# A change to a kernel

A Trainium2 kernel in raw Bass. Each change is traced through the code before it is run; then its result is given, and at the end why.

## The inputs

From the reference program:

~~~python
kernel_name = 'mk_adj_preln_d1_adj_r2_ff9b28'
_drawn_inputs = setup_inputs
def setup_inputs(seed: int=0):
    np.random.seed(seed)
    _w = jnp.asarray
    def _rec_inputs():
        import jax
        import jax.numpy as jnp
        _gk = jax.random.key(seed)
        x = -0.0005963 + 1.001 * jax.random.normal(jax.random.fold_in(_gk, 1), (2048, 256), jnp.float32)
        _w = (1.0 + jnp.arange(2048, dtype=jnp.float32)) ** (-0.5)
        _w = _w / _w.mean()
        _pij = jnp.clip(0.0078125 * _w[:, None] * _w[None, :], 0.0, 1.0)
        _a = jax.random.uniform(jax.random.fold_in(_gk, 2), (2048, 2048)) < _pij
        _af = _a.astype(jnp.float32)
        adj = _af
        return (x, adj)
    x, adj = _rec_inputs()
    def _L0_gnn_setup():
        import jax, jax.numpy as jnp
        import numpy as np
        N = 3072
        D_IN = 256
        D_OUT = 256
        DENSITY = 0.005
        key = jax.random.key(seed)
        ks = jax.random.split(key, 12)
        x = jax.random.normal(ks[0], (N, D_IN), dtype=jnp.float32)
        adj_a = (jax.random.uniform(ks[1], (N, N)) < DENSITY).astype(jnp.float32)
        adj_b = (jax.random.uniform(ks[2], (N, N)) < DENSITY).astype(jnp.float32)
        W_sa = jax.random.normal(ks[3], (D_IN, D_OUT), dtype=jnp.float32) * (1.414 / np.sqrt(D_IN + D_OUT))
        a_sa = jax.random.normal(ks[4], (1, 2 * D_OUT), dtype=jnp.float32) * (1.414 / np.sqrt(1 + 2 * D_OUT))
        stdv = 1.0 / np.sqrt(D_OUT)
        W_gcnb = jax.random.uniform(ks[5], (D_IN, D_OUT), minval=-stdv, maxval=stdv, dtype=jnp.float32)
        b_gcnb = jax.random.uniform(ks[6], (D_OUT,), minval=-stdv, maxval=stdv, dtype=jnp.float32)
        s = 1.0 / np.sqrt(2 * D_IN)
        Wa = jax.random.uniform(ks[7], (1, 2 * D_IN), minval=-s, maxval=s, dtype=jnp.float32)
        ba = jax.random.uniform(ks[8], (1,), minval=-s, maxval=s, dtype=jnp.float32)
        Wb = jax.random.uniform(ks[9], (1, 2 * D_IN), minval=-s, maxval=s, dtype=jnp.float32)
        bb = jax.random.uniform(ks[10], (1,), minval=-s, maxval=s, dtype=jnp.float32)
        return {'x': x, 'adj_a': adj_a, 'adj_b': adj_b, 'W_sa': W_sa, 'a_sa': a_sa, 'W_gcnb': W_gcnb, 'b_gcnb': b_gcnb, 'Wa': Wa, 'ba': ba, 'Wb': Wb, 'bb': bb}
    _L0_gnn_all = _L0_gnn_setup()
    _L0_gnn_in = {k: v for k, v in _L0_gnn_all.items() if k in ('W_sa', 'a_sa', 'W_gcnb', 'b_gcnb', 'Wa', 'ba', 'Wb', 'bb')}
    del _L0_gnn_all
    return {'x': x, 'adj': adj, 'L0_gnn_W_sa': _L0_gnn_in['W_sa'], 'L0_gnn_a_sa': _L0_gnn_in['a_sa'], 'L0_gnn_W_gcnb': _L0_gnn_in['W_gcnb'], 'L0_gnn_b_gcnb': _L0_gnn_in['b_gcnb'], 'L0_gnn_Wa': _L0_gnn_in['Wa'], 'L0_gnn_ba': _L0_gnn_in['ba'], 'L0_gnn_Wb': _L0_gnn_in['Wb'], 'L0_gnn_bb': _L0_gnn_in['bb']}
def setup_inputs(seed=0):
    import zlib
    import numpy as np
    out = dict(_drawn_inputs(seed))
    spreads = {}
    factors = {'L0_gnn_W_sa': 2.942, 'L0_gnn_a_sa': 8.0, 'L0_gnn_b_gcnb': 23.426, 'L0_gnn_Wa': 4.262}
    for name, (base, spread) in spreads.items():
        noise = np.random.default_rng([zlib.crc32(name.encode()), seed]).standard_normal(out[name].shape)
        drawn = base * np.exp(spread * noise) if base else spread * noise
        out[name] = jnp.asarray(drawn.astype(out[name].dtype))
    for name, factor in factors.items():
        out[name] = (out[name] * factor).astype(out[name].dtype)
    return out
~~~

## The kernel

This version passes the check below. Parts that the changes do not touch are left out, as marked.

~~~python
from contextlib import ExitStack
import math
import concourse.bass as bass
from concourse import mybir
F32 = mybir.dt.float32
F16 = mybir.dt.float16
ALU = mybir.AluOpType
ACT = mybir.ActivationFunctionType
P = 128
N = 2048
D = 256
NT = N // P
KT = D // P
GT = 4
NG = NT // GT
CW = 512
NC = N // CW
# ... lines 18 to 20 left out
ZRING = 3
LAG = 2
ESLOT = 12
ADJ = 3
AGG = 3
BANK = 512
H_SCALE = 2.0 ** 8
W_SCALE = 2.0 ** 5
PROD = H_SCALE * W_SCALE
MV_SCALE = 2.0 ** 4
E_SCALE = 2.0 ** 15
FAR = 60000.0
LN_EPS = 1e-5
SUM_EPS = 1e-5
SLOPE = 0.01
SL, SR, CA, CB = range(4)
# ... lines 37 to 64 stand in the diff
        var_s = sb("var_s", [P, NT], F32)
        neg_mean = sb("neg_mean", [P, NT], F32)
        rstd = sb("rstd", [P, NT], F32)
        shift = sb("shift", [P, NT], F32)
        nat_hi = sb("nat_hi", [P, NT, D], F16)
        nat_lo = sb("nat_lo", [P, NT, D], F16)
# ... lines 71 to 77 stand in the diff
        eps_col = sb("eps_col", [P, NT], F32)
        gate_c = sb("gate_c", [P, NT, 2], F32)
        sl_row = sb("sl_row", [P, N], F32)
# ... lines 81 to 92 stand in the diff
        gate_t = sb("gate_t", [P, 2, 2, 2], F32)
        gate_b = sb("gate_b", [P, 2, 2], F32)
        den = sb("den", [P, 2, 2], F32)
        rden = sb("rden", [P, 2, 2], F32)
        weight_a = sb("weight_a", [P, 2, 2], F32)
        part_b = sb("part_b", [P, 2, D], F32)
# ... lines 99 to 115 stand in the diff
        rstd_ready = sem("rstd_ready")
        norm_ready = sem("norm_ready")
        h0_done = sem("h0_done")
        nat_high = sem("nat_high")
        nat_ready = sem("nat_ready")
        turned = sem("turned")
        h0t_high = sem("h0t_high")
        h0t_ready = sem("h0t_ready")
        wide_product = sem("wide_product")
        exs_ready = sem("exs_ready")
        factors_done = sem("factors_done")
        scales_ready = sem("scales_ready")
        mv_high = sem("mv_high")
        mv_ready = sem("mv_ready")
        column_done = sem("column_done")
        column_high = sem("column_high")
        narrow_ready = sem("narrow_ready")
        sl_turned = sem("sl_turned")
        sl_ready = sem("sl_ready")
# ... lines 135 to 145 left out
        gate_arg = sem("gate_arg")
        b_read = sem("b_read")
        gate_tanh = sem("gate_tanh")
        gate_b_done = sem("gate_b_done")
        b_gated = sem("b_gated")
        a_done = sem("a_done")
        den_done = sem("den_done")
        rden_done = sem("rden_done")
        weight_done = sem("weight_done")
        a_read = sem("a_read")
        tanh_done = sem("tanh_done")
        res_ready = sem("res_ready")
        wt_sb = c_sb[:, C_WT:C_END].rearrange("p (k d) -> p k d", k=KT)
# ... lines 159 to 169 stand in the diff
            sp.wait_ge(res_ready, NPAIR)
            sp.dma_start(out[:, NT - 2, :], res[:, 1, 0, :]).then_inc(res_free[1], 16)
            for k, cols in enumerate(last_halves):
                sp.wait_ge(res_ready, NPAIR + 1 + k)
                sp.dma_start(out[:, NT - 1, cols], res[:, 1, 1, cols]).then_inc(res_free[1], 16)
            sp.wait_ge(res_free[0], 16 * (NPAIR // 2))
            sp.wait_ge(res_free[1], 16 * (NPAIR // 2 + 2))
        @block.gpsimd
        def _(pool):
# ... lines 179 to 224 stand in the diff
            load_adj(7)
# ... lines 226 to 264 stand in the diff
                    act.wait_ge(post_product, 2 * (c - AGG) + 2)
                bank = B_BANKS[c]
                act.activation(agg_hi[:, c % AGG, :, :], ps[:, bank:bank + 2, :], ACT.Copy, scale=1.0 / H_SCALE)\
                    .then_inc(agg_high, 1)
            def act_exp(n):
                act.wait_ge(z_done, n + 1)
                act.activation(z[:, n % ZRING, :, :], z[:, n % ZRING, :, :], ACT.Exp, bias=log_e[:, 0:1],
                               scale=SLOPE - 1.0).then_inc(exp_done, 1)
# ... lines 273 to 285 stand in the diff
                if p >= 2:
                    act.wait_ge(weight_done, p - 1)
                act.activation(gate_t[:, p % 2, :, :], gate_in[:, p % 2, :, :], ACT.Tanh, scale=0.5).then_inc(gate_tanh, 1)
            def gated(p):
                act.wait_ge(b_read, p + 1)
                act.wait_ge(gate_b_done, p + 1)
                if p >= 2:
                    act.wait_ge(a_read, p - 1)
                for q in range(2):
                    ins = act.activation(gated_b[:, p % 2, q, :], part_b[:, q, :], ACT.Copy, scale=gate_b[:, p % 2, q:q + 1])
                ins.then_inc(b_gated, 1)
# ... lines 297 to 339 stand in the diff
                    agg_highs(1)
                    half_added(3)
                if n == 10:
                    agg_highs(2)
                    gates(0)
                if n == 11:
                    gated(0)
                if n == 13:
                    gates(1)
                if n == 14:
                    gated(1)
                    squashed(0, 0)
                if n == 16:
                    squashed(1, 1)
                if n == 19:
                    agg_highs(3)
# ... lines 356 to 364 left out
                if 4 * p + 10 >= NE:
                    gates(p)
                if 4 * p + 11 >= NE:
                    gated(p)
                if 4 * p + 14 >= NE:
                    squashed(p, p)
            gates(6)
            gated(6)
            squashed(6, 6)
            gates(7)
            gated(7)
            squashed(7, 7, slice(0, 1))
            for k, cols in enumerate(last_halves):
# ... lines 378 to 421 stand in the diff
                dve.wait_ge(agg_high, c + 1)
                bank = B_BANKS[c]
                dve.scalar_tensor_tensor(out=agg_lo[:, c % AGG, :, :], in0=ps[:, bank:bank + 2, :], scalar=1.0 / H_SCALE,
                                         in1=agg_hi[:, c % AGG, :, :], op0=ALU.mult, op1=ALU.subtract).then_inc(agg_ready, 1)
            def dve_far(n):
                c, j = n // JP, 2 * (n % JP)
                dve.wait_ge(adj_landed[piece_of(c, j)], 16)
                if n >= 2:
                    dve.wait_ge(z_done, n - 1)
                dve.tensor_scalar(far[:, n % 2, :, :], adj16[:, c % ADJ, j:j + 2, :], -FAR, FAR, ALU.mult, ALU.add)\
                    .then_inc(far_ready, 1)
            def dve_z(n):
                c, j = n // JP, 2 * (n % JP)
                if j == 0:
                    dve.wait_ge(sl_ready, c + 1)
                if n >= ZRING:
                    dve.wait_ge(e_ready, n - ZRING + 1)
                dve.wait_ge(far_ready, n + 1)
                for u in range(2):
                    ins = dve.scalar_tensor_tensor(out=z[:, n % ZRING, u, :], in0=sl_row[:, c * CW:(c + 1) * CW],
                                                   scalar=exs[:, j + u, SR:SR + 1], in1=far[:, n % 2, u, :],
                                                   op0=ALU.add, op1=ALU.max)
                ins.then_inc(z_done, 1)
            def dve_low(n):
                dve.wait_ge(e_high, n + 1)
                s = 2 * (n % ESLOT)
                dve.tensor_tensor(e_lo[:, s:s + 2, :], z[:, n % ZRING, :, :], e_hi[:, s:s + 2, :], ALU.subtract)\
                    .then_inc(e_ready, 1)
            def b_parts(p):
                dve.wait_ge(post_product, p + 1)
                if p == 0:
                    dve.wait_ge(narrow_ready, 2)
                if p >= 2:
                    dve.wait_ge(gate_tanh, p - 1)
                dve.scalar_tensor_tensor(out=gate_in[:, p % 2, :, :], in0=ps[:, 6:8, D:D + 2], scalar=1.0 / W_SCALE,
# ... lines 457 to 463 stand in the diff
                dve.wait_ge(gate_tanh, p + 1)
                if p >= 2:
                    dve.wait_ge(b_gated, p - 1)
                dve.tensor_scalar(gate_b[:, p % 2, :], gate_t[:, p % 2, :, 1], 1.0, None, ALU.add).then_inc(gate_b_done, 1)
            def a_weights(p, n, done, q=slice(0, 2)):
                s = p % 2
                ts = slice(2 * p + q.start, 2 * p + q.stop)
                banks = slice(2 * s + q.start, 2 * s + q.stop)
                dve.wait_ge(a_done, done)
                dve.tensor_tensor(den[:, s, q], ps[:, banks, D], eps_col[:, ts], ALU.add).then_inc(den_done, 1)
                dve.wait_ge(den_done, n + 1)
                dve.reciprocal(rden[:, s, q], den[:, s, q]).then_inc(rden_done, 1)
                dve.wait_ge(rden_done, n + 1)
                dve.scalar_tensor_tensor(out=weight_a[:, s, q], in0=gate_t[:, s, q, 0], scalar=1.0, in1=rden[:, s, q],
                                         op0=ALU.add, op1=ALU.mult).then_inc(weight_done, 1)
            def logits(p, n, q=range(2)):
# ... lines 480 to 484 left out
                for qq in q:
                    ins = dve.scalar_tensor_tensor(out=logit[:, s, qq, :], in0=ps[:, 2 * s + qq, 0:D],
                                                   scalar=weight_a[:, s, qq:qq + 1], in1=gated_b[:, s, qq, :],
                                                   op0=ALU.mult, op1=ALU.add)
                ins.then_inc(a_read, 1)
            def results(p, n, q=slice(0, 2), cols=slice(0, D)):
                s = p % 2
                dve.wait_ge(tanh_done, n + 1)
                if p >= 2:
                    dve.wait_ge(res_free[s], 16 * (p // 2))
                if p == 0:
                    dve.wait_ge(xh_ready, NG)
                ts = slice(2 * p + q.start, 2 * p + q.stop)
                dve.scalar_tensor_tensor(out=res[:, s, q, cols], in0=logit[:, s, q, cols], scalar=0.5, in1=x_sb[:, ts, cols],
                                         op0=ALU.mult, op1=ALU.add).then_inc(res_ready, 1)
            def a_side(p):
                a_weights(p, p, p + 1)
# ... lines 502 to 530 stand in the diff
                    dve_far(n + 1)
                dve_z(n)
                if n >= LAG:
                    dve_low(n - LAG)
                if n == 2:
                    agg_lows(0)
                if n == 7:
                    agg_lows(1)
                if n == 10:
                    b_parts(0)
                    agg_lows(2)
                if n == 11:
                    b_gates(0)
# ... lines 544 to 580 left out
            b_gates(7)
            a_weights(7, 7, 8, slice(0, 1))
            logits(7, 7, range(1))
            results(7, 7, slice(0, 1))
            a_weights(7, 8, 9, slice(1, 2))
            for k, cols in enumerate(last_halves):
                dve.wait_ge(weight_done, 9)
                dve.wait_ge(a_done, 9 + k)
                dve.scalar_tensor_tensor(out=logit[:, 1, 1, cols], in0=ps[:, last_banks[k], cols],
                                         scalar=weight_a[:, 1, 1:2], in1=gated_b[:, 1, 1, cols],
                                         op0=ALU.mult, op1=ALU.add).then_inc(a_read, 1)
                results(7, 8 + k, slice(1, 2), cols)
        @block.tensor
# ... lines 594 to 632 stand in the diff
                    pe.wait_ge(mv_ready, NT)
                if j0 == 0 and c >= 2:
# ... lines 635 to 642 stand in the diff
                                            adj16[:, c % ADJ, j, :], start=(j == 0 and h == 0), stop=(j == NT - 1 and h == 1))
                if j1 == NT:
                    ins.then_inc(b_done, 1)
# ... lines 646 to 652 stand in the diff
                    pe.wait_ge(agg_ready, c + 1)
# ... lines 654 to 660 stand in the diff
                s = (2 * (c * JP + j // 2)) % (2 * ESLOT) + j % 2
                i1 = slice(tile * P, (tile + 1) * P)
                pe.matmul(ps[:, bank, cols], e_hi[:, s, i1], mv_lo[:, j, cols], start=(j == 0), stop=False)
                pe.matmul(ps[:, bank, cols], e_hi[:, s, i1], mv_hi[:, j, cols], start=False, stop=False)
                return pe.matmul(ps[:, bank, cols], e_lo[:, s, i1], mv_hi[:, j, cols], start=False, stop=(j == NT - 1))
            def a_pair(p):
                c, pr = p // 2, p % 2
                if p == 0:
                    pe.wait_ge(sl_ready, NG)
                    pe.wait_ge(narrow_ready, 1)
                    pe.wait_ge(mv_ready, NT)
                if p >= 2:
                    pe.wait_ge(a_read, p - 1)
                for j in range(NT):
                    if j % 2 == 0 and pr == 0:
                        pe.wait_ge(e_ready, c * JP + j // 2 + 1)
                    for q in range(2):
                        ins = a_products(2 * (p % 2) + q, c, j, 2 * pr + q)
                    if j == NT - 1:
                        ins.then_inc(a_done, 1)
                    elif j % 2 == 1 and pr == 1:
                        ins.then_inc(e_used, 1)
                    if j == NT // 2:
                        post(p)
            def last_pair():
                p, c = NPAIR - 1, NC - 1
                pe.wait_ge(a_read, p - 1)
                for j in range(NT):
                    ins = a_products(2, c, j, 2)
                    if j == NT // 2:
                        post(p)
                ins.then_inc(a_done, 1)
                for k, cols in enumerate(last_halves):
                    if k == 1:
                        pe.wait_ge(a_read, p)
                    width = D // 2 + (1 if k == 0 else 0)
# ... lines 697 to 702 stand in the diff
                    ins = pe.matmul(wl_bank[:, k, :], wt_sb[:, m, k * P:(k + 1) * P],
                                    c_sb[:, C_AVEC + 2 * m:C_AVEC + 2 * m + 2], start=(m == 0), stop=(m == KT - 1))
# ... lines 705 to 726 stand in the diff
            b_products(3, 0, 16)
            for p in range(2, NPAIR - 1):
                a_pair(p)
            last_pair()
def kernel(x, adj, L0_gnn_W_sa, L0_gnn_a_sa, L0_gnn_W_gcnb, L0_gnn_b_gcnb, L0_gnn_Wa, L0_gnn_ba, L0_gnn_Wb, L0_gnn_bb):
    import numpy as np
    import concourse.bacc as bacc
    from concourse.bass_utils import run_bass_kernel_spmd
    x, adj, w_sa, a_sa, w_g, b_g, w_a, b_a, w_b, b_b = (np.asarray(a) for a in (
        x, adj, L0_gnn_W_sa, L0_gnn_a_sa, L0_gnn_W_gcnb, L0_gnn_b_gcnb, L0_gnn_Wa, L0_gnn_ba, L0_gnn_Wb, L0_gnn_bb))
# ... lines 737 to 750 stand in the diff
    out = nc.dram_tensor("out", (P, NT, D), F32, kind="ExternalOutput").ap()
    build(nc, *args, out)
    got = run_bass_kernel_spmd(nc, [arrays], core_ids=[0])
    return np.asarray(got.results[0]["out"]).transpose(1, 0, 2).reshape(N, D)
~~~

## The check

Each version is built for the chip and then run in the instruction-level simulator with its race detector on. The run must end, and the outputs must be finite and agree with the reference within bounds. A version can fail by a data race, a semaphore race, a deadlock, NaN or inf, wrong values, a read of memory that it has not written, or a refusal by the build. The simulator fills memory that was never written with NaN and refuses most reads of bytes that still belong to an earlier tile. The race detector takes semaphore waits and drains, with what follows from them, as order. Queue order serves between TensorE's matmuls and transposes, except in the row-tile case below; on another engine it does not order a compute instruction's write after an earlier compute instruction's read, whatever the distance. It also counts as data races, when nothing orders them, two engines on one PSUM bank and 32-partition quadrant, reads included; two matmuls from different row tiles of one tiling mode into one bank and quadrant; and two Pool instructions in which different Q7 cores both read or both write the same 16 partitions, the cores being counted from each operand's start partition. A wait on an engine's compute instruction covers its earlier compute instructions. Most reads of SBUF or PSUM bytes last written under another tensor's name are refused, padding included.

## Change 1, to the kernel above

~~~diff
--- before.py
+++ after.py
@@ -37,28 +37,39 @@
 NX = 4
 WA = D + NX
 WG = D + 2
-C_AVEC, C_BAB, C_BIAS = 0, 4, 6
-C_WT = C_BIAS + D
+C_AVEC, C_WT = 0, 4
 C_END = C_WT + KT * D
-WIDE_BANKS = (2, 3, 6, 7)
+R_BAB, R_BIAS = 0, 2
+R_END = R_BIAS + D
+NU = NT // 2
+WARM = 16
+X_PARTS = ((0, 2), (2, 4), (4, 8), (8, 12), (12, 16))
+WIDE_BANKS = (2, 6)
 B_BANKS = (4, 6, 4, 4)
 ADJ_PIECES = ((0, 0, 4), (0, 4, 8), (0, 8, 16), (1, 0, 8), (1, 8, 16), (2, 0, 8), (2, 8, 16), (3, 0, 8), (3, 8, 16))
+def x_part(u):
+    return next(i for i, (lo, hi) in enumerate(X_PARTS) if lo <= 2 * u < hi)
 def piece_of(c, j):
     return next(i for i, (pc, lo, hi) in enumerate(ADJ_PIECES) if pc == c and lo <= j < hi)
-def build(nc, x, adj_t, weights, consts, out):
+def build(nc, x, adj_t, w_wide, w_post, consts, rows, out):
     with ExitStack() as ctx:
         def sb(name, shape, dt):
             return ctx.enter_context(nc.sbuf_tensor(name, shape, dt))
         def sem(name):
             return ctx.enter_context(nc.semaphore(name))
         ps = ctx.enter_context(nc.psum_tensor("ps", [P, 8, BANK], F32))
-        w_sb = sb("w_sb", [P, KT, WA + WG], F32)
+        wa_sb = sb("wa_sb", [P, KT, WA], F32)
+        wg_sb = sb("wg_sb", [P, KT, WG], F32)
         c_sb = sb("c_sb", [P, C_END], F32)
-        w_hi = sb("w_hi", [P, KT, WA + WG], F16)
-        w_lo = sb("w_lo", [P, KT, WA + WG], F16)
+        r_sb = sb("r_sb", [P, R_END], F32)
+        wa_hi = sb("wa_hi", [P, KT, WA], F16)
+        wa_lo = sb("wa_lo", [P, KT, WA], F16)
+        wg_hi = sb("wg_hi", [P, KT, WG], F16)
+        wg_lo = sb("wg_lo", [P, KT, WG], F16)
         ident = sb("ident", [P, P], F32)
         log_e = sb("log_e", [P, 1], F32)
-        power = sb("power", [P, GT], F32)
+        log_s = sb("log_s", [P, 1], F32)
+        power = sb("power", [P, 2], F32)
         x_sb = sb("x_sb", [P, NT, D], F32)
         stats = sb("stats", [P, NT, 6], F32)
         mean_var = sb("mean_var", [P, NT, 2], F32)
@@ -71,7 +82,6 @@
         mv_hi = sb("mv_hi", [P, NT, D + 2], F16)
         mv_lo = sb("mv_lo", [P, NT, D + 2], F16)
         exs = sb("exs", [P, NT, NX], F32)
-        factor_r = sb("factor_r", [P, NT], F32)
         factor_l = sb("factor_l", [P, NT], F32)
         scale_a = sb("scale_a", [P, NT], F32)
         column = sb("column", [P, NT], F32)
@@ -81,12 +91,11 @@
         adj16 = sb("adj16", [P, ADJ, NT, CW], F16)
         e_hi = sb("e_hi", [P, 2 * ESLOT, CW], F16)
         e_lo = sb("e_lo", [P, 2 * ESLOT, CW], F16)
-        scratch = sb("scratch", [P, 4096], F32)
-        h0 = scratch[:, 0:2048].rearrange("p (s t d) -> p s t d", s=2, t=GT)
-        h0t_hi = scratch[:, 2048:3072].bitcast(F16).rearrange("p (s k n) -> p s k n", s=2, k=KT)
-        h0t_lo = scratch[:, 3072:4096].bitcast(F16).rearrange("p (s k n) -> p s k n", s=2, k=KT)
-        z = scratch[:, 0:ZRING * 2 * CW].rearrange("p (s u n) -> p s u n", s=ZRING, u=2)
-        far = scratch[:, ZRING * 2 * CW:4096].bitcast(F16).rearrange("p (s u n) -> p s u n", s=2, u=2)
+        h0t_hi = e_hi[:, 16:24, :].rearrange("p (k s) n -> p k (s n)", k=KT)
+        h0t_lo = e_lo[:, 16:24, :].rearrange("p (k s) n -> p k (s n)", k=KT)
+        zeros = e_hi[:, 0, :]
+        z = sb("z", [P, ZRING, 2, CW], F32)
+        far = sb("far", [P, 2, 2, CW], F16)
         agg_hi = sb("agg_hi", [P, AGG, KT, CW], F16)
         agg_lo = sb("agg_lo", [P, AGG, KT, CW], F16)
         gate_in = sb("gate_in", [P, 2, 2, 2], F32)
@@ -99,17 +108,23 @@
         gated_b = sb("gated_b", [P, 2, 2, D], F32)
         logit = sb("logit", [P, 2, 2, D], F32)
         res = sb("res", [P, 2, 2, D], F32)
-        x_landed = [sem(f"x_landed{g}") for g in range(NG)]
+        x_landed = [sem(f"x_landed{i}") for i in range(len(X_PARTS))]
+        x_back = [sem(f"x_back{g}") for g in range(NG)]
         c_landed = sem("c_landed")
-        w_landed = sem("w_landed")
+        wa_landed = sem("wa_landed")
+        wg_landed = sem("wg_landed")
+        rows_landed = sem("rows_landed")
         adj_landed = [sem(f"adj_landed{i}") for i in range(len(ADJ_PIECES))]
         res_free = [sem(f"res_free{s}") for s in range(2)]
         ident_ready = sem("ident_ready")
         consts_ready = sem("consts_ready")
         wl_product = sem("wl_product")
         wl_ready = sem("wl_ready")
-        w_high = sem("w_high")
-        w_ready = sem("w_ready")
+        zeros_ready = sem("zeros_ready")
+        wa_high = sem("wa_high")
+        wa_ready = sem("wa_ready")
+        wg_high = sem("wg_high")
+        wg_ready = sem("wg_ready")
         stats_done = sem("stats_done")
         moments_done = sem("moments_done")
         var_ready = sem("var_ready")
@@ -159,11 +174,27 @@
         wl_bank = ps[:, 7, 0:2 * KT].rearrange("p (k n) -> p k n", k=KT)
         last_halves = (slice(D // 2, D), slice(0, D // 2))
         last_banks = (3, 1)
+        def turn_bank(u):
+            return ps[:, u % 2, :].rearrange("p (k n) -> p k n", k=KT)
         block = ctx.enter_context(nc.Block())
         @block.sync
         def _(sp):
+            def load_x(i):
+                lo, hi = X_PARTS[i]
+                sp.dma_start(x_sb[:, lo:hi, :], x[:, lo:hi, :]).then_inc(x_landed[i], 16)
+            load_x(0)
+            load_x(1)
+            sp.dma_start(c_sb[:, :], consts).then_inc(c_landed, 16)
+            sp.dma_start(wa_sb[:, :, :], w_wide).then_inc(wa_landed, 16)
+            for i in range(2, len(X_PARTS)):
+                load_x(i)
+            sp.dma_start(wg_sb[:, :, :], w_post).then_inc(wg_landed, 16)
+            sp.dma_start(r_sb[:, :], rows).then_inc(rows_landed, 16)
+            sp.wait_ge(turned, NU)
+            sp.wait_ge(nat_ready, NU)
             for g in range(NG):
-                sp.dma_start(x_sb[:, g * GT:(g + 1) * GT, :], x[:, g * GT:(g + 1) * GT, :]).then_inc(x_landed[g], 16)
+                ts = slice(g * GT, (g + 1) * GT)
+                sp.dma_start(x_sb[:, ts, :], x[:, ts, :]).then_inc(x_back[g], 16)
             for p in range(NPAIR - 1):
                 sp.wait_ge(res_ready, p + 1)
                 sp.dma_start(out[:, 2 * p:2 * p + 2, :], res[:, p % 2, :, :]).then_inc(res_free[p % 2], 16)
@@ -179,46 +210,44 @@
             def load_adj(i):
                 c, lo, hi = ADJ_PIECES[i]
                 pool.dma_start(adj16[:, c % ADJ, lo:hi, :], adj_t[c, :, lo:hi, :]).then_inc(adj_landed[i], 16)
-            def norms(g):
-                ts = slice(g * GT, (g + 1) * GT)
-                pool.wait_ge(var_ready, g + 1)
+            def norms(u):
+                ts = slice(2 * u, 2 * u + 2)
+                pool.wait_ge(var_ready, u + 1)
                 pool.tensor_tensor(rstd[:, ts], var_s[:, ts], power[:, :], ALU.pow).then_inc(rstd_ready, 1)
-                pool.wait_ge(rstd_ready, g + 1)
+                pool.wait_ge(rstd_ready, u + 1)
                 pool.tensor_tensor(shift[:, ts], neg_mean[:, ts], rstd[:, ts], ALU.mult).then_inc(norm_ready, 1)
-            def scales(g):
-                ts = slice(g * GT, (g + 1) * GT)
-                pool.wait_ge(factors_done, g + 1)
-                pool.tensor_scalar(scale_a[:, ts], factor_r[:, ts], MV_SCALE / PROD, None, ALU.mult).then_inc(scales_ready, 1)
             pool.memset(power[:, :], -0.5).then_inc(ident_ready, 1)
             pool.memset(ident[:, :], 0.0).then_inc(ident_ready, 1)
             pool.wait_ge(ident_ready, 2)
             pool.affine_select(out=ident[:, :], in_=ident[:, :], compare_op=ALU.not_equal, fill=1.0,
                                base=0, pattern=[[-1, P]], channel_multiplier=1).then_inc(ident_ready, 1)
-            pool.wait_ge(x_landed[1], 16)
+            pool.wait_ge(x_landed[0], 16)
             load_adj(0)
             norms(0)
+            norms(1)
             load_adj(1)
-            norms(1)
+            norms(2)
+            norms(3)
             load_adj(2)
+            norms(4)
             load_adj(3)
-            norms(2)
+            norms(5)
             load_adj(4)
-            scales(0)
-            norms(3)
-            scales(1)
+            norms(6)
+            norms(7)
             load_adj(5)
             load_adj(6)
-            scales(2)
-            scales(3)
-            pool.tensor_scalar(column[:, :], factor_r[:, :], MV_SCALE, None, ALU.mult).then_inc(column_done, 1)
+            pool.wait_ge(scales_ready, NU)
+            pool.tensor_scalar(column[:, :], scale_a[:, :], PROD, None, ALU.mult).then_inc(column_done, 1)
             pool.wait_ge(column_done, 1)
             pool.tensor_copy(mv_hi[:, :, D], column[:, :]).then_inc(column_high, 1)
             pool.wait_ge(column_high, 1)
             pool.tensor_tensor(mv_lo[:, :, D], column[:, :], mv_hi[:, :, D], ALU.subtract).then_inc(narrow_ready, 1)
+            pool.wait_ge(factors_done, 1)
             pool.tensor_scalar(eps_col[:, :], factor_l[:, :], SUM_EPS * E_SCALE * MV_SCALE, None, ALU.mult)
-            pool.wait_ge(exs_ready, 2 * NG)
+            pool.wait_ge(rows_landed, 16)
             for m in range(2):
-                ins = pool.tensor_scalar(gate_c[:, :, m], exs[:, :, CA + m], c_sb[:, C_BAB + m:C_BAB + m + 1], None, ALU.add)
+                ins = pool.tensor_scalar(gate_c[:, :, m], exs[:, :, CA + m], r_sb[:, R_BAB + m:R_BAB + m + 1], None, ALU.add)
             ins.then_inc(narrow_ready, 1)
             pool.wait_ge(b_done, 1)
             pool.wait_ge(far_ready, JP)
@@ -226,39 +255,30 @@
             load_adj(8)
         @block.scalar
         def _(act):
-            act.dma_start(c_sb[:, :], consts).then_inc(c_landed, 16)
-            act.wait_ge(x_landed[0], 16)
-            act.dma_start(w_sb[:, :, :], weights).then_inc(w_landed, 16)
-            def h0_tiles(g):
-                act.wait_ge(norm_ready, g + 1)
-                if g >= 2:
-                    act.wait_ge(turned, g - 1)
-                    act.wait_ge(nat_ready, g - 1)
-                for t in range(g * GT, (g + 1) * GT):
-                    act.activation(h0[:, g % 2, t % GT, :], x_sb[:, t, :], ACT.Relu, bias=shift[:, t:t + 1],
+            def h0_tiles(u):
+                act.wait_ge(norm_ready, u + 1)
+                for t in range(2 * u, 2 * u + 2):
+                    act.activation(x_sb[:, t, :], x_sb[:, t, :], ACT.Relu, bias=shift[:, t:t + 1],
                                    scale=rstd[:, t:t + 1]).then_inc(h0_done, 1)
-            def nat_highs(g):
-                act.wait_ge(h0_done, (g + 1) * GT)
-                act.activation(nat_hi[:, g * GT:(g + 1) * GT, :], h0[:, g % 2, :, :], ACT.Copy).then_inc(nat_high, 1)
-            def h0t_highs(g):
-                act.wait_ge(turned, g + 1)
-                if g >= 2:
-                    act.wait_ge(wide_product, (g - 1) * GT)
-                for k in range(KT):
-                    act.activation(h0t_hi[:, g % 2, k, :], ps[:, k, :], ACT.Copy).then_inc(h0t_high, 1)
-            def factors(g):
-                ts = slice(g * GT, (g + 1) * GT)
-                act.wait_ge(exs_ready, 2 * g + 2)
-                act.activation(factor_r[:, ts], exs[:, ts, SR], ACT.Exp, scale=-SLOPE)
-                act.activation(factor_l[:, ts], exs[:, ts, SL], ACT.Exp, scale=SLOPE).then_inc(factors_done, 1)
-            def mv_highs(g):
-                act.wait_ge(scales_ready, g + 1)
-                for t in range(g * GT, (g + 1) * GT):
-                    act.activation(mv_hi[:, t, 0:D], ps[:, WIDE_BANKS[t % GT], 0:D], ACT.Copy,
+            def nat_highs(u):
+                ts = slice(2 * u, 2 * u + 2)
+                act.wait_ge(h0_done, 2 * u + 2)
+                act.activation(nat_hi[:, ts, :], x_sb[:, ts, :], ACT.Copy).then_inc(nat_high, 1)
+            def h0t_highs(u):
+                act.wait_ge(turned, u + 1)
+                act.activation(h0t_hi[:, :, 2 * u * P:(2 * u + 2) * P], turn_bank(u),
+                               ACT.Copy).then_inc(h0t_high, 1)
+            def mv_highs(u):
+                act.wait_ge(exs_ready, u + 1)
+                act.activation(scale_a[:, 2 * u:2 * u + 2], exs[:, 2 * u:2 * u + 2, SR], ACT.Exp, bias=log_s[:, 0:1],
+                               scale=-SLOPE).then_inc(scales_ready, 1)
+                act.wait_ge(scales_ready, u + 1)
+                for t in range(2 * u, 2 * u + 2):
+                    act.activation(mv_hi[:, t, 0:D], ps[:, WIDE_BANKS[u % 2] + t % 2, 0:D], ACT.Copy,
                                    scale=scale_a[:, t:t + 1]).then_inc(mv_high, 1)
-            def sl_rows(g):
-                act.wait_ge(sl_turned, g + 1)
-                act.activation(sl_row[:, g * CW:(g + 1) * CW], ps[:, 0, :], ACT.Copy).then_inc(sl_ready, 1)
+            def sl_rows(c):
+                act.wait_ge(sl_turned, c + 1)
+                act.activation(sl_row[:, c * CW:(c + 1) * CW], ps[:, c % 2, :], ACT.Copy).then_inc(sl_ready, 1)
             def agg_highs(c):
                 act.wait_ge(b_done, c + 1)
                 if c >= AGG:
@@ -273,13 +293,14 @@
             def act_high(n):
                 if n >= ESLOT:
                     act.wait_ge(e_used, n - ESLOT + 1)
+                elif n == 8:
+                    act.wait_ge(wide_product, NT)
                 act.wait_ge(exp_done, n + 1)
                 s = 2 * (n % ESLOT)
                 act.activation(e_hi[:, s:s + 2, :], z[:, n % ZRING, :, :], ACT.Copy).then_inc(e_high, 1)
             def half_added(g):
                 xs = x_sb[:, g * GT:(g + 1) * GT, :]
-                act.wait_ge(h0_done, NT)
-                act.wait_ge(moments_done, NT)
+                act.wait_ge(x_back[g], 16)
                 act.activation(xs, xs, ACT.Copy, bias=0.5).then_inc(xh_ready, 1)
             def gates(p):
                 act.wait_ge(gate_arg, p + 1)
@@ -297,43 +318,36 @@
             def squashed(p, n, q=slice(0, 2), cols=slice(0, D)):
                 act.wait_ge(a_read, n + 1)
                 act.activation(logit[:, p % 2, q, cols], logit[:, p % 2, q, cols], ACT.Tanh, scale=0.25).then_inc(tanh_done, 1)
+            act.wait_ge(wl_product, 1)
+            act.wait_ge(wa_landed, 16)
+            act.activation(wa_sb[:, :, D:D + 2], wl_bank, ACT.Copy).then_inc(wl_ready, 1)
             h0_tiles(0)
-            act.wait_ge(wl_product, 1)
-            act.wait_ge(w_landed, 16)
-            act.activation(w_sb[:, :, D:D + 2], wl_bank, ACT.Copy).then_inc(wl_ready, 1)
-            act.wait_ge(wl_ready, 1)
-            act.activation(w_hi[:, :, 0:WA], w_sb[:, :, 0:WA], ACT.Copy, scale=W_SCALE).then_inc(w_high, 1)
             h0t_highs(0)
+            h0_tiles(1)
             nat_highs(0)
-            h0_tiles(1)
-            h0t_highs(1)
-            nat_highs(1)
-            factors(0)
-            h0_tiles(2)
-            mv_highs(0)
+            act.wait_ge(consts_ready, 1)
+            for u in range(NU):
+                if u + 1 < NU:
+                    h0t_highs(u + 1)
+                if u + 2 < NU:
+                    h0_tiles(u + 2)
+                if u + 1 < NU:
+                    nat_highs(u + 1)
+                mv_highs(u)
+            act.activation(factor_l[:, :], exs[:, :, SL], ACT.Exp, scale=SLOPE).then_inc(factors_done, 1)
             sl_rows(0)
-            h0t_highs(2)
-            nat_highs(2)
-            factors(1)
-            h0_tiles(3)
-            mv_highs(1)
             sl_rows(1)
-            h0t_highs(3)
-            nat_highs(3)
-            factors(2)
-            mv_highs(2)
-            act.activation(w_hi[:, :, WA:], w_sb[:, :, WA:], ACT.Copy, scale=W_SCALE).then_inc(w_high, 1)
-            factors(3)
-            sl_rows(2)
-            mv_highs(3)
-            sl_rows(3)
-            act.wait_ge(consts_ready, 1)
+            act.wait_ge(wg_landed, 16)
+            act.activation(wg_hi[:, :, :], wg_sb[:, :, :], ACT.Copy, scale=W_SCALE).then_inc(wg_high, 1)
             for n in range(NE):
                 act_exp(n)
                 if n >= 1:
                     act_high(n - 1)
+                if n == 0:
+                    agg_highs(0)
                 if n == 1:
-                    agg_highs(0)
+                    sl_rows(2)
+                    sl_rows(3)
                 if n in (2, 3, 4):
                     half_added(n - 2)
                 if n == 6:
@@ -378,44 +392,49 @@
                 squashed(7, 8 + k, slice(1, 2), cols)
         @block.vector
         def _(dve):
-            dve.memset(log_e[:, :], math.log(E_SCALE)).then_inc(consts_ready, 1)
-            def moments(g):
-                dve.wait_ge(x_landed[g], 16)
-                for t in range(g * GT, (g + 1) * GT):
+            dve.memset(zeros, 0.0).then_inc(zeros_ready, 1)
+            dve.memset(log_e[:, :], math.log(E_SCALE))
+            dve.memset(log_s[:, :], math.log(MV_SCALE / PROD)).then_inc(consts_ready, 1)
+            def moments(u):
+                dve.wait_ge(x_landed[x_part(u)], 16)
+                for t in range(2 * u, 2 * u + 2):
                     dve.bn_stats(stats[:, t, :], x_sb[:, t, :]).then_inc(stats_done, 1)
-                for t in range(g * GT, (g + 1) * GT):
+                for t in range(2 * u, 2 * u + 2):
                     dve.wait_ge(stats_done, t + 1)
                     dve.bn_aggr(mean_var[:, t, :], stats[:, t, :]).then_inc(moments_done, 1)
-                ts = slice(g * GT, (g + 1) * GT)
-                dve.wait_ge(moments_done, (g + 1) * GT)
+                ts = slice(2 * u, 2 * u + 2)
+                dve.wait_ge(moments_done, 2 * u + 2)
                 dve.tensor_scalar(neg_mean[:, ts], mean_var[:, ts, 0], -1.0, None, ALU.mult)
                 dve.tensor_scalar(var_s[:, ts], mean_var[:, ts, 1], LN_EPS, H_SCALE ** -2, ALU.add, ALU.mult)\
                     .then_inc(var_ready, 1)
-            def w_lows(part):
-                cols = slice(0, WA) if part == 0 else slice(WA, WA + WG)
-                dve.wait_ge(w_high, part + 1)
-                dve.scalar_tensor_tensor(out=w_lo[:, :, cols], in0=w_sb[:, :, cols], scalar=W_SCALE,
-                                         in1=w_hi[:, :, cols], op0=ALU.mult, op1=ALU.subtract).then_inc(w_ready, 1)
-            def h0t_lows(g):
-                for k in range(KT):
-                    dve.wait_ge(h0t_high, g * KT + k + 1)
-                    dve.tensor_tensor(h0t_lo[:, g % 2, k, :], ps[:, k, :], h0t_hi[:, g % 2, k, :], ALU.subtract)\
-                        .then_inc(h0t_ready, 1)
-            def nat_lows(g):
-                dve.wait_ge(nat_high, g + 1)
-                ts = slice(g * GT, (g + 1) * GT)
-                dve.tensor_tensor(nat_lo[:, ts, :], h0[:, g % 2, :, :], nat_hi[:, ts, :], ALU.subtract).then_inc(nat_ready, 1)
-            def narrow_results(g):
-                for h in range(2):
-                    t = g * GT + 2 * h
-                    bank = WIDE_BANKS[2 * h]
-                    dve.wait_ge(wide_product, t + 2)
-                    dve.tensor_scalar(exs[:, t:t + 2, :], ps[:, bank:bank + 2, D:D + NX], 1.0 / PROD, None, ALU.mult)\
-                        .then_inc(exs_ready, 1)
-            def mv_lows(g):
-                for t in range(g * GT, (g + 1) * GT):
+            def w_wide():
+                dve.wait_ge(wl_ready, 1)
+                dve.tensor_scalar(wa_hi[:, :, :], wa_sb[:, :, :], W_SCALE, None, ALU.mult).then_inc(wa_high, 1)
+                dve.wait_ge(wa_high, 1)
+                dve.scalar_tensor_tensor(out=wa_lo[:, :, :], in0=wa_sb[:, :, :], scalar=W_SCALE, in1=wa_hi[:, :, :],
+                                         op0=ALU.mult, op1=ALU.subtract).then_inc(wa_ready, 1)
+            def w_post_low():
+                dve.wait_ge(wg_high, 1)
+                dve.scalar_tensor_tensor(out=wg_lo[:, :, :], in0=wg_sb[:, :, :], scalar=W_SCALE, in1=wg_hi[:, :, :],
+                                         op0=ALU.mult, op1=ALU.subtract).then_inc(wg_ready, 1)
+            def h0t_lows(u):
+                dve.wait_ge(h0t_high, u + 1)
+                cols = slice(2 * u * P, (2 * u + 2) * P)
+                dve.tensor_tensor(h0t_lo[:, :, cols], turn_bank(u), h0t_hi[:, :, cols],
+                                  ALU.subtract).then_inc(h0t_ready, 1)
+            def nat_lows(u):
+                ts = slice(2 * u, 2 * u + 2)
+                dve.wait_ge(nat_high, u + 1)
+                dve.tensor_tensor(nat_lo[:, ts, :], x_sb[:, ts, :], nat_hi[:, ts, :], ALU.subtract).then_inc(nat_ready, 1)
+            def narrow_results(u):
+                bank = WIDE_BANKS[u % 2]
+                dve.wait_ge(wide_product, 2 * u + 2)
+                dve.tensor_scalar(exs[:, 2 * u:2 * u + 2, :], ps[:, bank:bank + 2, D:D + NX], 1.0 / PROD, None, ALU.mult)\
+                    .then_inc(exs_ready, 1)
+            def mv_lows(u):
+                for t in range(2 * u, 2 * u + 2):
                     dve.wait_ge(mv_high, t + 1)
-                    dve.scalar_tensor_tensor(out=mv_lo[:, t, 0:D], in0=ps[:, WIDE_BANKS[t % GT], 0:D],
+                    dve.scalar_tensor_tensor(out=mv_lo[:, t, 0:D], in0=ps[:, WIDE_BANKS[u % 2] + t % 2, 0:D],
                                              scalar=scale_a[:, t:t + 1], in1=mv_hi[:, t, 0:D],
                                              op0=ALU.mult, op1=ALU.subtract).then_inc(mv_ready, 1)
             def agg_lows(c):
@@ -457,7 +476,7 @@
                                          in1=gate_c[:, 2 * p:2 * p + 2, :], op0=ALU.mult, op1=ALU.add).then_inc(gate_arg, 1)
                 if p >= 1:
                     dve.wait_ge(b_gated, p)
-                bias = c_sb[:, C_BIAS:C_BIAS + D].rearrange("p (o d) -> p o d", o=1).broadcast_to([P, 2, D])
+                bias = r_sb[:, R_BIAS:R_BIAS + D].rearrange("p (o d) -> p o d", o=1).broadcast_to([P, 2, D])
                 dve.scalar_tensor_tensor(out=part_b[:, :, :], in0=ps[:, 6:8, 0:D], scalar=1.0 / W_SCALE, in1=bias,
                                          op0=ALU.mult, op1=ALU.add).then_inc(b_read, 1)
             def b_gates(p):
@@ -502,29 +521,20 @@
                 logits(p, p)
             moments(0)
             moments(1)
-            w_lows(0)
+            w_wide()
             h0t_lows(0)
+            moments(2)
             nat_lows(0)
-            moments(2)
-            narrow_results(0)
-            h0t_lows(1)
-            nat_lows(1)
-            mv_lows(0)
-            moments(3)
-            narrow_results(1)
-            h0t_lows(2)
-            nat_lows(2)
-            mv_lows(1)
-            narrow_results(2)
-            h0t_lows(3)
-            nat_lows(3)
-            mv_lows(2)
-            narrow_results(3)
-            w_lows(1)
-            mv_lows(3)
-            dve.wait_ge(h0t_ready, NG * KT)
-            dve.wait_ge(wide_product, NT)
-            dve.wait_ge(exs_ready, 2 * NG)
+            for u in range(NU):
+                if u + 1 < NU:
+                    h0t_lows(u + 1)
+                if u + 3 < NU:
+                    moments(u + 3)
+                narrow_results(u)
+                if u + 1 < NU:
+                    nat_lows(u + 1)
+                mv_lows(u)
+            w_post_low()
             dve_far(0)
             for n in range(NE):
                 if n + 1 < NE:
@@ -594,39 +604,38 @@
         def _(pe):
             three = [(k, a, b) for k in range(KT) for a, b in ((0, 0), (0, 1), (1, 0))]
             h0t = (h0t_hi, h0t_lo)
-            w2 = (w_hi, w_lo)
+            wa2 = (wa_hi, wa_lo)
+            wg2 = (wg_hi, wg_lo)
             nat = (nat_hi, nat_lo)
             agg = (agg_hi, agg_lo)
-            def turn(g):
-                if g >= 1:
-                    pe.wait_ge(h0t_ready, g * KT)
-                if g >= 2:
-                    pe.wait_ge(sl_ready, g - 1)
+            def turn(u):
+                if u >= 2:
+                    pe.wait_ge(h0t_ready, u - 1)
+                for t in range(2 * u, 2 * u + 2):
+                    pe.wait_ge(h0_done, t + 1)
+                    for k in range(KT):
+                        ins = pe.transpose(turn_bank(u)[:, k, t % 2 * P:(t % 2 + 1) * P], x_sb[:, t, k * P:(k + 1) * P], ident[:, :])
+                ins.then_inc(turned, 1)
+            def wide(u):
+                pe.wait_ge(h0t_ready, u + 1)
+                if u == 0:
+                    pe.wait_ge(wa_ready, 1)
+                for t in range(2 * u, 2 * u + 2):
+                    if u >= 2:
+                        pe.wait_ge(mv_ready, t - 3)
+                    for i, (k, a, b) in enumerate(three):
+                        ins = pe.matmul(ps[:, WIDE_BANKS[u % 2] + t % 2, 0:WA], h0t[a][:, k, t * P:(t + 1) * P],
+                                        wa2[b][:, k, :], start=(i == 0), stop=(i == len(three) - 1))
+                    ins.then_inc(wide_product, 1)
+            def sl_rows(c):
+                pe.wait_ge(exs_ready, 2 * c + 2)
+                if c < 2:
+                    pe.wait_ge(h0t_ready, NU)
+                else:
+                    pe.wait_ge(sl_ready, c - 1)
                 for t in range(GT):
-                    pe.wait_ge(h0_done, g * GT + t + 1)
-                    for k in range(KT):
-                        ins = pe.transpose(ps[:, k, t * P:(t + 1) * P], h0[:, g % 2, t, k * P:(k + 1) * P], ident[:, :])
-                ins.then_inc(turned, 1)
-            def wide(g):
-                pe.wait_ge(h0t_ready, (g + 1) * KT)
-                if g == 0:
-                    pe.wait_ge(w_ready, 1)
-                    pe.wait_ge(wl_ready, 1)
-                for t in range(GT):
-                    if g:
-                        pe.wait_ge(mv_ready, g * GT + t - GT + 1)
-                    for i, (k, a, b) in enumerate(three):
-                        ins = pe.matmul(ps[:, WIDE_BANKS[t], 0:WA], h0t[a][:, g % 2, k, t * P:(t + 1) * P],
-                                        w2[b][:, k, 0:WA], start=(i == 0), stop=(i == len(three) - 1))
-                    ins.then_inc(wide_product, 1)
-            def sl_rows(g):
-                pe.wait_ge(exs_ready, 2 * g + 2)
-                pe.wait_ge(h0t_ready, min(g + 2, NG) * KT)
-                if g:
-                    pe.wait_ge(sl_ready, g)
-                for t in range(GT):
-                    ins = pe.transpose(ps[:, 0, t * P:(t + 1) * P],
-                                       exs[:, g * GT + t, SL:SL + 1].broadcast_to([P, P]), ident[:, :])
+                    ins = pe.transpose(ps[:, c % 2, t * P:(t + 1) * P],
+                                       exs[:, c * GT + t, SL:SL + 1].broadcast_to([P, P]), ident[:, :])
                 ins.then_inc(sl_turned, 1)
             def b_products(c, j0, j1):
                 if j0 == 0 and c == 1:
@@ -635,8 +644,8 @@
                     pe.wait_ge(agg_ready, 1 if c == 2 else 3)
                 for j in range(j0, j1):
                     pe.wait_ge(adj_landed[piece_of(c, j)], 16)
-                    if c == 0 and j % GT == 0:
-                        pe.wait_ge(nat_ready, j // GT + 1)
+                    if c == 0:
+                        pe.wait_ge(nat_ready, j // 2 + 1)
                     for k in range(KT):
                         for h in range(2):
                             ins = pe.matmul(ps[:, B_BANKS[c] + k, :], nat[h][:, j, k * P:(k + 1) * P],
@@ -646,7 +655,7 @@
             def post(p):
                 c, pr = p // 2, p % 2
                 if p == 0:
-                    pe.wait_ge(w_ready, 2)
+                    pe.wait_ge(wg_ready, 1)
                     pe.wait_ge(agg_ready, 2)
                 else:
                     pe.wait_ge(b_read, p)
@@ -654,7 +663,7 @@
                 for q in range(2):
                     cols = slice((2 * pr + q) * P, (2 * pr + q + 1) * P)
                     for i, (k, a, b) in enumerate(three):
-                        ins = pe.matmul(ps[:, 6 + q, 0:WG], agg[a][:, c % AGG, k, cols], w2[b][:, k, WA:WA + WG],
+                        ins = pe.matmul(ps[:, 6 + q, 0:WG], agg[a][:, c % AGG, k, cols], wg2[b][:, k, :],
                                         start=(i == 0), stop=(i == len(three) - 1))
                 ins.then_inc(post_product, 1)
             def a_products(bank, c, j, tile, cols=slice(0, D + 1)):
@@ -697,6 +706,9 @@
                     for j in range(NT):
                         ins = a_products(last_banks[k], c, j, 3, slice(cols.start, cols.start + width))
                     ins.then_inc(a_done, 1)
+            pe.wait_ge(zeros_ready, 1)
+            for i in range(WARM):
+                pe.matmul(ps[:, 6, :], zeros[:, 0:P], zeros, start=True, stop=True)
             pe.wait_ge(c_landed, 16)
             for k in range(KT):
                 for m in range(KT):
@@ -705,22 +717,17 @@
             ins.then_inc(wl_product, 1)
             pe.wait_ge(ident_ready, 3)
             turn(0)
-            wide(0)
-            turn(1)
-            b_products(0, 0, 4)
-            wide(1)
+            for u in range(NU):
+                if u + 1 < NU:
+                    turn(u + 1)
+                wide(u)
+                b_products(0, 2 * u, 2 * u + 2)
             sl_rows(0)
-            turn(2)
-            b_products(0, 4, 8)
-            wide(2)
             sl_rows(1)
-            turn(3)
-            b_products(0, 8, 12)
-            wide(3)
+            b_products(1, 0, 8)
             sl_rows(2)
-            b_products(0, 12, 16)
             sl_rows(3)
-            b_products(1, 0, 16)
+            b_products(1, 8, 16)
             b_products(2, 0, 16)
             a_pair(0)
             a_pair(1)
@@ -737,14 +744,15 @@
     left = np.stack([w_a.reshape(2, D)[0], w_b.reshape(2, D)[0]], axis=1)
     right = np.stack([w_a.reshape(2, D)[1], w_b.reshape(2, D)[1]], axis=1)
     room = np.zeros((D, 2), w_sa.dtype)
-    weights = np.concatenate([w_sa, room, right, w_g, left], axis=1).reshape(KT, P, WA + WG).transpose(1, 0, 2)
+    w_wide = np.concatenate([w_sa, room, right], axis=1).reshape(KT, P, WA).transpose(1, 0, 2)
+    w_post = np.concatenate([w_g, left], axis=1).reshape(KT, P, WG).transpose(1, 0, 2)
     wt = w_sa.T.reshape(KT, P, D).transpose(1, 0, 2).reshape(P, KT * D)
     a_vec = a_sa.reshape(2, KT, P).transpose(2, 1, 0).reshape(P, 2 * KT)
-    rows = [np.broadcast_to(v.reshape(1, -1), (P, v.size)) for v in (b_a, b_b, b_g)]
-    consts = np.concatenate([a_vec, *rows, wt], axis=1)
+    rows = np.concatenate([np.broadcast_to(v.reshape(1, -1), (P, v.size)) for v in (b_a, b_b, b_g)], axis=1)
+    consts = np.concatenate([a_vec, wt], axis=1)
     x_l = x.reshape(NT, P, D).transpose(1, 0, 2)
     adj_t = adj.reshape(NC, CW, NT, P).transpose(0, 3, 2, 1)
-    arrays = {"x": x_l, "adj_t": adj_t, "weights": weights, "consts": consts}
+    arrays = {"x": x_l, "adj_t": adj_t, "w_wide": w_wide, "w_post": w_post, "consts": consts, "rows": rows}
     arrays = {f"in_{k}": np.ascontiguousarray(v) for k, v in arrays.items()}
     nc = bacc.Bacc("TRN2", target_bir_lowering=False, num_devices=1)
     args = [nc.dram_tensor(k, v.shape, mybir.dt.from_np(v.dtype), kind="ExternalInput").ap() for k, v in arrays.items()]
~~~

### Trace

1. The diff, hunk by hunk.
   - Constants: `C_AVEC, C_WT = 0, 4`, rows `R_BAB`, `R_BIAS`, units of two tiles (`NU`=8), `X_PARTS`, `WIDE_BANKS = (2, 6)`.
   - Buffers: `w_*` splits into `wa_*` and `wg_*`; `r_sb` and `log_s` are new; `factor_r` and `scratch` go. `h0t_hi/lo` become views of `e_hi/e_lo` slots 16–23, `zeros` is `e_hi` slot 0, and `z` and `far` are tensors of their own.
   - Semaphores: `x_back`, `zeros_ready`, `wa_*`, `wg_*`, `rows_landed`.
   - Sync: all input loads but those of `adj16`, then a reload of `x_sb`.
   - Pool: norms per unit; `column` is built from `scale_a`.
   - ACT: Relu in place in `x_sb`, `scale_a` by Exp with bias, new order.
   - DVE: per-unit loop; three waits before `dve_far(0)` go.
   - PE: warm-up on bank 6, turns in banks 0/1, new order.
   - Host: arrays are split.

2. Space. The old tensors add up, per partition, to x 16384, nat 16384, mv 16512, sl_row 8192, adj16 49152, e 49152, scratch 16384, agg 12288, part_b/gated_b/logit/res 14336, weights 8288, c 3096, ident 512, small ones 1620: 212300 bytes. `z` 12288 plus `far` 4096 equals the old scratch. The weights and constants only split. The rest is −64 −8 +4, so 212232. The Trainium skill gives about 208 KiB usable, 212992 bytes. Rounding each tensor to 32 bytes gives about 212512, which still fits.

3. Views. `e_hi[:, 16:24, :]` with k=2 gives s=4, so 4·512 = 2048 columns per k, one per node. `turn_bank(u)` is [P,2,256], matching `2 * u * P:(2 * u + 2) * P`. The tensor names stay `e_hi` and `e_lo`, so no bytes change name.

4. Are the aliased bytes overwritten early? Pair n uses slots 2n and 2n+1, so slots 16–23 are n=8..11. At n==8, `act.wait_ge(wide_product, NT)` covers every PE read of `h0t`, and PE had waited `h0t_ready`, which covers DVE's reads of `h0t_hi`. DVE writes `e_lo` slot 16 only after `e_high` 9, behind that ACT wait. For slot 0, `act_high(0)` follows `exp_done`, `z_done`, `sl_ready` and `sl_turned`, a later PE instruction than the warm-up matmuls.

5. Warm-up. `zeros` is memset and `pe.wait_ge(zeros_ready, 1)` precedes 16 fp16 matmuls into bank 6, 512 fp32 wide, one whole bank. Nothing else holds bank 6 then. `wl_bank` in bank 7 is read by ACT before `wl_ready`. PE first writes bank 7 again in `wide(1)`, after `wa_ready`, which follows `wl_ready`.

6. In-place Relu. `norm_ready` u+1 follows `var_ready` u+1, which follows `moments_done` 2u+2 and hence the `bn_stats` reads. Pool waits `rstd_ready` before its own read, and `power` is [P,2] like the slices. `nat_highs` waits `h0_done` 2u+2 and PE waits t+1.

7. Reload. Who still reads h0 in `x_sb`? PE (covered by `turned` 8), ACT's copy and DVE's `nat_lows` (covered by `nat_ready` 8). SP waits both before the DMAs. `half_added(g)` waits `x_back[g]` 16, each semaphore having one DMA; the results wait `xh_ready`. The residual therefore reads the original x plus 0.5 as before.

8. Turn banks. `turn(2)` waits `h0t_ready` 1, `turn(7)` waits 6: unit u−2 was read by ACT and then by DVE, which had waited `h0t_high`. ACT and DVE reads of one bank are serial by that wait, and the other bank is PE's.

9. Wide banks. Unit 0 uses 2,3, unit 1 uses 6,7, unit 2 uses 2,3 again. Tile 4 waits `mv_ready` 1, tile 5 waits 2, tile 15 waits 12, each tile t−4 done. `narrow_results` precedes `mv_lows` on DVE, and ACT had waited `exs_ready` before reading. ACT on tile t+1 and DVE on tile t are in different banks. `b_products(0)` keeps banks 4,5.

10. `scale_a`: exp(−SLOPE·sr + log(2^-9)) equals factor·MV_SCALE/PROD, and ACT waits `scales_ready` u+1 before using its own output. `column` = `scale_a`·PROD is factor·MV_SCALE, as before. `log_s` is covered by `consts_ready`, which also covers the earlier `log_e` memset.

11. Removed `exs_ready` waits. Does DVE read `exs` as a pointer scalar too soon in `dve_z(0)`? A same-engine read after write is not safe by issue order, as the Trainium skill's VectorE page says. But `dve_z(0)` waits `sl_ready` 1, and ACT issues `sl_rows(0)` only after `mv_highs(7)` with its `exs_ready` 8 wait. That chain returns to DVE. Pool's `gate_c` follows `scales_ready` 8, behind the same wait. `factor_l` is on ACT after it.

12. Other removed waits. `h0t_ready` and `wide_product` before `dve_far(0)` protected scratch, which no longer exists. DVE's `r_sb` read in `b_parts(0)` follows `narrow_ready` 2, which Pool increments after `rows_landed`.

13. Progress, first trips. PE: turn 0, turn 1, wide 0, b 0–1, turn 2. ACT: tiles 0, high 0, tiles 1, nat 0, high 1, tiles 2, nat 1, mv 0. `wide(0)` needs `h0t_lows(0)` and `w_wide`, both early. `b_products(0,0,2)` needs `nat_lows(0)`, after `moments(2)`, which needs only x part 2. `nat_lows(1)` needs ACT's `h0_tiles(2)`, hence Pool's `norms(2)` from `moments(2)`: done. In a middle trip u=4, PE's `turn(5)` needs `h0_tiles(5)`, issued by ACT in u=3 from `moments(5)`, issued by DVE in u=2. At u=7 no further turn is needed and `mv_lows(7)` brings `mv_ready` to 16.

14. Progress, after the loop. PE's `sl_rows(0)` and `sl_rows(1)` need `h0t_ready` 8. `b_products(1,0,8)` needs `mv_ready` 16. `sl_rows(2)` needs `sl_ready` 1, given before ACT's exp loop. ACT at n=0 waits `b_done` 1, finished in unit 7; at n=1 it waits `sl_turned` 3 and 4, which do not need later ACT work. `b_done` counts only the call with j1=16. `dve_z(8)` needs `sl_ready` 2, `dve_z(16)` needs 3. `agg_lows(0)` at n=2 releases `b_products(2)`. No cycle appears.

15. Sl banks: `sl_rows(2)` rewrites bank 0 after `sl_ready` 1, `sl_rows(3)` bank 1 after 2. `a_pair(0)` waits `sl_ready` 4 and `mv_ready` 16 before banks 0–3.

16. Host: the dict order x, adj_t, w_wide, w_post, consts, rows matches `build`. The DVE function `w_wide` shadows the argument only in its own scope. Wide columns are w_sa, two filled by ACT, then right; post columns are w_g and left; `R_BIAS`=2 follows two scalars.

17. No fault was found. The riskiest access is the reuse of the `h0t` bytes as E slots, closed by `act.wait_ge(wide_product, NT)` at n==8; next is the removed `exs_ready` wait on DVE, closed through ACT's `sl_ready`. A few scheduling lines are left out, so small doubt remains. The forecast is a pass.

Verdict before the run: it passes the check (chance of passing: 87 in 100).

### Result

The version passed the check. It also gave the right result on a Trainium2 chip.

## Why change 1 passed

A near version failed with a data race:

~~~text
PsumBankConflict: PSUM bank conflict (core 0): PE WRITE(ps) and the earlier DVE READ(ps) both use PSUM bank 0, partitions 0-31, and nothing orders them: the earlier instruction is DVE instruction #18 and engine PE is only synchronized with DVE instructions through #15.
Prior Instruction I-541 : DVE TensorTensor wait:S[h0t_high]>=1 out=[dt.float16@e_lo_set+8192:[[12288, 128], [2048, 2], [1, 256]]] in=[dt.float32@ps_set:[[4096, 128], [512, 2], [1, 256]], dt.float16@e_hi_set+8192:[[12288, 128], [2048, 2], [1, 256]]] op=AluOpType.subtract  update:S[h0t_ready]++1
[cut]
~~~

From that version to this one:

~~~diff
--- before.py
+++ after.py
@@ -175,4 +175,6 @@
         last_halves = (slice(D // 2, D), slice(0, D // 2))
         last_banks = (3, 1)
+        def turn_bank(u):
+            return ps[:, u % 2, :].rearrange("p (k n) -> p k n", k=KT)
         block = ctx.enter_context(nc.Block())
         @block.sync
@@ -265,5 +267,5 @@
             def h0t_highs(u):
                 act.wait_ge(turned, u + 1)
-                act.activation(h0t_hi[:, :, 2 * u * P:(2 * u + 2) * P], ps[:, 0:KT, (u % 2) * 2 * P:(u % 2 + 1) * 2 * P],
+                act.activation(h0t_hi[:, :, 2 * u * P:(2 * u + 2) * P], turn_bank(u),
                                ACT.Copy).then_inc(h0t_high, 1)
             def mv_highs(u):
@@ -419,5 +421,5 @@
                 dve.wait_ge(h0t_high, u + 1)
                 cols = slice(2 * u * P, (2 * u + 2) * P)
-                dve.tensor_tensor(h0t_lo[:, :, cols], ps[:, 0:KT, (u % 2) * 2 * P:(u % 2 + 1) * 2 * P], h0t_hi[:, :, cols],
+                dve.tensor_tensor(h0t_lo[:, :, cols], turn_bank(u), h0t_hi[:, :, cols],
                                   ALU.subtract).then_inc(h0t_ready, 1)
             def nat_lows(u):
@@ -613,6 +615,5 @@
                     pe.wait_ge(h0_done, t + 1)
                     for k in range(KT):
-                        cols = slice(t % 4 * P, (t % 4 + 1) * P)
-                        ins = pe.transpose(ps[:, k, cols], x_sb[:, t, k * P:(k + 1) * P], ident[:, :])
+                        ins = pe.transpose(turn_bank(u)[:, k, t % 2 * P:(t % 2 + 1) * P], x_sb[:, t, k * P:(k + 1) * P], ident[:, :])
                 ins.then_inc(turned, 1)
             def wide(u):
~~~

`turn(1)` is the first exposed place: `if u >= 2` guards its `h0t_ready` wait, so PE may transpose unit 1 while DVE subtracts unit 0. What keeps this right is `ps[:, u % 2, :]` in `turn_bank`: unit 0 lies wholly in bank 0 and unit 1 in bank 1. `turn(2)` returns to bank 0 only after `h0t_ready` 1, by which time ACT and then DVE have read it. Each later `turn(u)` waits only for unit u−2, so against DVE's read of unit u−1 it relies on the same split.

The near version put k in the bank dimension, `ps[:, 0:KT, ...]`, so each unit occupied a 256-column half of both banks. The message shows that read: DVE waits `h0t_high` 1 and reads `[512, 2], [1, 256]`, two banks. The PE instruction is cut. It is likely a transpose of `turn(1)`, because `turn(2)` waits `h0t_ready` 1, which that very subtract increments. ACT's unit 0 read was already ordered: it precedes `h0_tiles(1)` in ACT's queue, and PE waits `h0_done` 3.

The rule is in the message and in the Trainium skill's PSUM page: engines collide per bank and 32-partition quadrant, disjoint columns included. By that page the near version would also be at risk on a chip (not run).

The trace in hindsight. The forecast was right. Step 8 decided it: `turn(2)` waits `h0t_ready` 1, `turn(7)` waits 6, and "the other bank is PE's". It does not spell out that `turn(1)` has no such wait, nor that every `turn(u)` relies on the bank split alone against DVE's read of unit u−1; the near run shows the fault that appears without that split. Step 17 ranks the `h0t` bytes reused as E slots as the riskiest access instead; that reuse is soundly closed by `wide_product` 16 at n==8.

The space sum of 212232 bytes, `scale_a` at 2^-9, tile 4 waiting `mv_ready` 1 and tile 15 waiting 12 all hold. The 32-byte rounding in step 2 is a guess, though the build did accept the sizes. The pass also settles the doubt that step 17 left over unprinted scheduling lines.

To carry over. When a PSUM staging buffer is split into alternating units so that one engine fills one while another drains the other, check that the units lie in different banks, not in different columns of shared banks, wherever no semaphore orders the fill after the drain.
